# A change to a kernel

A Trainium2 kernel in raw Bass. Each change is traced through the code before it is run; then its result is given, and at the end why.

## The inputs

From the reference program:

~~~python
kernel_name = 'mk_conv_preact_d2_conv_nchw128_a2fc7b'
~~~

The reference program's inputs, by name, type and shape:

~~~text
x: float32 [16, 128, 64, 64]
L0_conv_w_conv: float32 [128, 128, 3, 3]
L0_conv_w_off: float32 [18, 128, 3, 3]
L0_conv_b_off: float32 [18]
L0_conv_w_mask: float32 [9, 128, 3, 3]
L0_conv_b_mask: float32 [9]
L1_conv_ln1_g: float32 [128]
L1_conv_ln1_b: float32 [128]
L1_conv_skip_scale: float32 [128]
L1_conv_skip_scale2: float32 [128]
L1_conv_ln2_g: float32 [128]
L1_conv_ln2_b: float32 [128]
L1_conv_in_proj_w: float32 [512, 128]
L1_conv_conv_w: float32 [256, 1, 3, 3]
L1_conv_conv_b: float32 [256]
L1_conv_x_proj_w: float32 [4, 40, 256]
L1_conv_dt_w: float32 [4, 256, 8]
L1_conv_dt_b: float32 [4, 256]
L1_conv_A_logs: float32 [1024, 16]
L1_conv_Ds: float32 [1024]
L1_conv_out_norm_g: float32 [256]
L1_conv_out_norm_b: float32 [256]
L1_conv_out_proj_w: float32 [128, 256]
L1_conv_cab_w1: float32 [42, 128, 3, 3]
L1_conv_cab_b1: float32 [42]
L1_conv_cab_w2: float32 [128, 42, 3, 3]
L1_conv_cab_b2: float32 [128]
L1_conv_ca_w1: float32 [4, 128, 1, 1]
L1_conv_ca_b1: float32 [4]
L1_conv_ca_w2: float32 [128, 4, 1, 1]
L1_conv_ca_b2: float32 [128]
~~~

## The kernel

This version passes the check below. Parts that the changes do not touch are left out, as marked.

~~~python
import numpy as np
from contextlib import ExitStack
import concourse.bass as bass
from concourse import mybir
from concourse.alu_op_type import AluOpType as ALU
F32 = mybir.dt.float32
I32 = mybir.dt.int32
ACT = mybir.ActivationFunctionType
AXIS = mybir.AxisListType
C = 128
H = W = 64
L = H * W
TAPS = 9
PH = H + 2
TY = H + 1
CELLS = TY * TY
CORNERS = 4
TILE = 128
TILES = L // TILE
GT = 3
GROUPS = TAPS // GT
NOFF = 2 * TAPS + TAPS
ROW = 512
CH = L // ROW
GROUP = 4
EPS = 1e-5
K = 4
N = 16
R = 8
DI = 2 * C
PB = K * N + K * R
PC = K * N
CM = C // 3
HALF = 64
CM2 = HALF + CM
PAIRS = 6
OB = 32
OFFS = 3 * OB
CS = C // 30
PART = 512
PARTS = L // PART
UNITS = K * PARTS
PW = PART // H
EXACT_ZERO = -104.0
LOG_MAX = 85.0
assert TILES == UNITS and PART == ROW
PACK = {}
def _pack(**widths):
    at = 0
    for name, width in widths.items():
        PACK[name] = (at, width)
        at += width
    return at
PACK_N = _pack(ident=128, group=128, woff=3 * OFFS, off_sum=NOFF, wconv=TAPS * C, in_proj=4 * C, proj_b=2 * PB, proj_c=2 * PC,
               out_proj=2 * C, ca1=CS, depthwise=TAPS, fast_rows=K, dt_b=K * 2, d_skip=K * 2,
               conv_b=2, out_g=2, out_b=2, ln1_g=1, ln1_b=1, ln2_g=1, ln2_b=1, skip=1, skip2=1, cab_b2=1, ca_b2=1)
SEED = dict(z_used=2, b_used=1, c_used=1, term_used=2 * N + 1, term_ready=1, t_done=2, t_used=1, conv_done=1, image_done=1,
            oproj_done=1, tiles_done=1)
def build(nc, B, x_in, pack_in, grid_in, boff_in, convw_in, logs_in, dtw_in, cab1_in, cab2_in, ca2_in, cab1b_in, ca1b_in, out):
    ctx = ExitStack()
    with ctx:
        def sb(name, shape, dt=F32):
            return ctx.enter_context(nc.sbuf_tensor(name, shape, dt))
        table = nc.dram_tensor("cell_table", [CELLS, CORNERS * C], F32, kind="Internal").ap()
        table_v = table.rearrange("(y x) (c k) -> x y c k", y=TY, c=CORNERS)
        x1_dram = nc.dram_tensor("x1_dram", [B, C, L], F32, kind="Internal").ap()
        comb_dram = nc.dram_tensor("comb_dram", [C, TAPS * C], F32, kind="Internal").ap()
        pack = sb("pack", [128, PACK_N])
        def wt(name):
            at, width = PACK[name]
            return pack[:, at:at + width]
# ... lines 72 to 78 left out
        one = sb("one", [128, 1])
# ... lines 80 to 89 left out
        fast_i = sb("fast_i", [1, 2], I32)
# ... lines 91 to 99 left out
        XS, PBC, ACC, SCR = 0, 2 * L, 4 * L, 6 * L
        arena = sb("arena", [128, SCR + (2 * 2 * 4 + 2) * PART])
        def carve(at, *shape):
            view = arena[0:shape[0], at:at + int(np.prod(shape[1:]))]
            if len(shape) == 3:
                view = view.rearrange("p (a b) -> p a b", a=shape[1])
            if len(shape) == 4:
                view = view.rearrange("p (a b c) -> p a b c", a=shape[1], b=shape[2])
            return view
# ... lines 109 to 111 left out
        acc = carve(ACC, 128, 2, L)
        scratch = carve(SCR, 128, 4, 4 * PART)
        step_x = carve(SCR + 16 * PART, 128, 2, PART)
        def bufs(par, j):
            s = scratch[:, 2 * par + j, :].rearrange("p (i n) -> p i n", i=4)
            return s[:, 0, :], s[:, 1, :], s[:, 2, :], s[:, 3, :], step_x[:, j, :]
        def both(par):
            s = [scratch[:, 2 * par:2 * par + 2, i * PART:(i + 1) * PART] for i in range(4)]
            return *s, step_x
# ... lines 121 to 149 left out
        psum = ctx.enter_context(nc.psum_tensor("psum", [128, 8, ROW], F32))
        B_BANK, C_BANK, BC_BANK, Z_BANK, T_BANK, V_BANK = 0, 1, 2, 3, 5, 7
        names = """consts loaded logs_ready init_done comb_made stored comb_loaded waits_passed
            x_loaded x_again x1_saved x1_loaded cab_loaded
            stat_in group_mean norm_ready pad_ready trans_done rows_ready rows_zero table_ready
            offt_done offt_zero offt_ready off_ready mask_in mask_exp index_now_set pre_done
            weighted t_done t_used conv_done image_done tiles_done
            gn_in gn_mean gn_scale xg_ready mean_done centred_ready square_ready var_done scale_ready scaled_ready
            ln_ready inner_done inner_ready projected_zero proj_done proj_ready taps_done inner2_ready pb_done pb_copied pc_done pc_copied bc_made
            z_done z_used soft_ready poly_ready step_ready flag_in flag_psum flag_set decay_ready decay_used
            b_done b_used c_done c_used bc_done term_ready term_used
            omean_done ocentred osquare ovar_done oscale oscaled gate_done gate_ready gated oproj_done mixed_init
            mixed_ready hidden_zero hidden_done hidden_ready branch_done branch_ready branch_sum sq_done sq_ready
            se_done se_ready x1_added""".split()
        S = {n: ctx.enter_context(nc.semaphore(n)) for n in names}
        gather_done = [ctx.enter_context(nc.semaphore(f"gather_done_{u}")) for u in range(2)]
        early_done = [ctx.enter_context(nc.semaphore(f"early_done_{i}")) for i in range(2 * GROUPS)]
        flag_of = {"act": nc.scalar.alloc_register("fast_act"), "pool": nc.gpsimd.alloc_register("fast_pool"),
                   "v": nc.vector.alloc_register("fast_v"), "pe": nc.tensor.alloc_register("fast_pe")}
        block = ctx.enter_context(nc.Block())
        padded_v = padded[:, :].rearrange("p (h w) -> p h w", h=PH)
        hidden_v = hidden.rearrange("p (h w) -> p h w", h=PH)
        projected_v = projected.rearrange("p (h w) -> p h w", h=PH)
        def wide(ap):
            return ap.rearrange("p (h w) -> p h w", w=W)
        def piece(ap, q):
            return ap[:, q * ROW:(q + 1) * ROW]
        def inner_rows(ap, q):
            return ap[:, 1 + 8 * q:9 + 8 * q, 1:1 + W]
        def tap_rows(ap, q, n):
            return ap[:, 8 * q + n // 3:8 * q + n // 3 + 8, n % 3:n % 3 + W]
        def part_of(ap, k, c):
            at = c if k < 2 else PARTS - 1 - c
            if k % 2 == 0:
                return ap[:, bass.ds(at * PART, PART)].rearrange("p (h w) -> p h w", w=W)
            return wide(ap)[:, :, bass.ds(at * PW, PW)]
        def local(ap, k):
            return ap.rearrange("p (h w) -> p h w", w=W if k % 2 == 0 else PW)
        def in_scan_order(ap, k):
            v = local(ap, k)
            return v if k % 2 == 0 else v.rearrange("p h w -> p w h")
        def linear(ap):
            return ap.rearrange("p (a b) -> p a b", b=W)
        def part2_of(ap, k, c):
            at = c if k < 2 else PARTS - 1 - c
            if k % 2 == 0:
                return ap[:, :, bass.ds(at * PART, PART)].rearrange("p j (h w) -> p j h w", w=W)
            return ap.rearrange("p j (h w) -> p j h w", w=W)[:, :, :, bass.ds(at * PW, PW)]
        def local2(ap, k):
            return ap.rearrange("p j (h w) -> p j h w", w=W if k % 2 == 0 else PW)
        def in_scan_order2(ap, k):
            v = local2(ap, k)
            return v if k % 2 == 0 else v.rearrange("p j h w -> p j w h")
        def linear2(ap):
            return ap.rearrange("p j (a b) -> p j a b", b=W)
        def spread(bank):
            return psum[:, bank:bank + 1, :].broadcast_to([128, 2, ROW])
        def own_wait(engine):
            engine.sem_inc(S["waits_passed"], 1)
        def walk(engine, unit):
            for k in range(K):
                def pair(h):
                    for par in range(2):
                        c = 2 * h + par
                        last = isinstance(c, int) and c == PARTS - 1
                        unit(k, c, par, (k, c + 1) if not last else (k + 1, 0) if k + 1 < K else None)
                if k == 0:
                    pair(0)
                with engine.Fori(1 if k == 0 else 0, PARTS // 2 - 1) as h:
                    pair(h)
                pair(PARTS // 2 - 1)
        def walk_tiles(engine, tile):
            tile(0, 0, True)
            tile(1, 1, True)
            with engine.Fori(1, TILES // 2 - 1) as h:
                for par in range(2):
                    tile(2 * h + par, par, True)
            tile(TILES - 2, 0, False)
            tile(TILES - 1, 1, False)
        def is_(t, number):
            return isinstance(t, int) and t == number
        def one_image(dram, a):
            return dram[bass.ds(a, 1), :, :].rearrange("b p l -> (b p) l")
        @block.sync
        def _(sp):
# ... lines 235 to 242 left out
            def pre0(a):
                sp.dma_start(x_tmp, one_image(x_in, a)).then_inc(S["x_loaded"], 16)
                sp.dma_start(grid, grid_in).then_inc(S["x_loaded"], 16)
                sp.wait_ge(S["rows_ready"], (a + 1) * 16)
                own_wait(sp)
                sp.wait_ge(S["rows_zero"], a + 1)
                sp.wait_ge(S["tiles_done"], a + SEED["tiles_done"])
                own_wait(sp)
                for dy in range(2):
                    for dx in range(2):
                        sp.dma_start(table_v[:, :, 2 * dy + dx, :],
                                     rows[dx:dx + TY, dy:dy + TY, :]).then_inc(S["table_ready"], 16)
            def layer1(b, with_next):
                sp.wait_ge(S["scaled_ready"], b * 2 * CH + CH)
                own_wait(sp)
                sp.dma_start(comb.rearrange("p t d -> p (t d)"), comb_dram).then_inc(S["comb_loaded"], 16)
                sp.wait_ge(S["tiles_done"], b + 1 + SEED["tiles_done"])
                own_wait(sp)
                sp.dma_start(one_image(x1_dram, b), image[:, :]).then_inc(S["x1_saved"], 16)
                sp.wait_ge(S["x1_saved"], (b + 1) * 16)
                own_wait(sp)
                if with_next:
                    sp.wait_ge(S["xg_ready"], b + 1)
                    own_wait(sp)
                    sp.dma_start(image[:, :], one_image(x_in, b + 1)).then_inc(S["x_again"], 16)
                sp.wait_ge(S["term_used"], (b + 1) * UNITS * 2 * N + SEED["term_used"])
                own_wait(sp)
                sp.wait_ge(S["step_ready"], (b + 1) * UNITS * 2)
                own_wait(sp)
                sp.dma_start(x1, one_image(x1_dram, b)).then_inc(S["x1_loaded"], 16)
                sp.dma_start(cab1, cab1_in).then_inc(S["cab_loaded"], 16)
                sp.dma_start(cab2, cab2_in).then_inc(S["cab_loaded"], 16)
            pre0(0)
            sp.dma_start(image[:, :], one_image(x_in, 0)).then_inc(S["x_again"], 16)
            if B > 1:
                with sp.Fori(0, B - 1) as b:
                    sp.wait_ge(S["pre_done"], 2 * (b + 1))
                    own_wait(sp)
                    sp.wait_ge(S["oproj_done"], b * CH + SEED["oproj_done"])
                    own_wait(sp)
                    pre0(b + 1)
# ... lines 284 to 289 left out
        def _(act):
# ... lines 291 to 293 left out
            def exp_and_log():
                own_wait(act)
                act.preload_act_table_set("natural_log_exp_and_others")
            def inv_sqrt(dst, src, bias, scale=1.0):
                act.activation(dst, src, ACT.Ln, bias=bias, scale=scale)
                act.drain()
                return act.activation(dst, dst, ACT.Exp, scale=-0.5)
            def pixel_rows(a):
                exp_and_log()
                act.wait_ge(S["stat_in"], 2 * a + 2)
                inv_sqrt(stat[:, 3:4], stat[:, 1:2], eps[:, 0:1]).then_inc(S["norm_ready"], 1)
                for q in range(H // 4):
                    act.wait_ge(S["trans_done"], a * 16 + q + 1)
                    act.copy(rows[:, 1 + 4 * q:5 + 4 * q, :],
                             psum[0:PH, 2 + q % 2, :].rearrange("p (r k) -> p r k", r=4)).then_inc(S["rows_ready"], 1)
                act.wait_ge(S["offt_zero"], a + 1)
            def offsets(a, q):
                act.wait_ge(S["offt_done"], a * CH + q + 1)
                for i in range(3):
                    at = slice(i * OB, (i + 1) * OB)
                    to, of = (slice(1, W), slice(0, W), slice(0, W - 1))[i], (slice(0, W - 1), slice(0, W), slice(1, W))[i]
                    last = act.activation(wide(piece(offsets_t[at, :], q))[:, :, to], wide(psum[at, 4 + q % 2, :])[:, :, of],
                                          ACT.Identity, bias=boff[at, 0:1])
                last.then_inc(S["offt_ready"], 1)
            def mask_exp(a):
                act.wait_ge(S["mask_in"], a + 1)
                act.activation(mask, mask, ACT.Exp, scale=-1.0).then_inc(S["mask_exp"], 1)
            def evacuate(a, t, m):
                tile = a * TILES + t
                act.wait_ge(S["t_done"], tile * GROUPS + m + 1 + SEED["t_done"])
                if m == 0:
                    act.wait_ge(S["conv_done"], tile + SEED["conv_done"])
                act.copy(samples_t[:, m * GT:(m + 1) * GT, :],
                         psum[:, T_BANK + m % 2, 0:GT * TILE].rearrange("p (n k) -> p n k", n=GT)).then_inc(S["t_used"], 1)
            def soft(b, k, c, par, j):
                unit = (b * K + k) * PARTS + c
                e, l, sq, r, u = bufs(par, j)
                bias = wt("dt_b")[:, 2 * k + j:2 * k + j + 1]
                act.wait_ge(S["z_done"], 2 * unit + j + 1)
                act.wait_ge(S["term_used"], 2 * N * (unit - 1) + SEED["term_used"])
                act.activation(e, psum[:, Z_BANK + j, :], ACT.Abs, bias=bias)
                act.activation(r, psum[:, Z_BANK + j, :], ACT.Relu, bias=bias).then_inc(S["z_used"], 1)
                act.drain()
                act.activation(e, e, ACT.Exp, scale=-1.0)
                act.drain()
                act.activation(l, e, ACT.Ln, bias=one[:, 0:1])
                act.activation(sq, e, ACT.Square, scale=float(0.5 ** 0.5)).then_inc(S["soft_ready"], 1)
            def layer1(b, with_next):
                if with_next:
                    pixel_rows(b + 1)
                else:
                    exp_and_log()
                act.wait_ge(S["gn_in"], 2 * b + 2)
                inv_sqrt(gn[:, 3:4], gn[:, 1:2], eps[:, 0:1]).then_inc(S["gn_scale"], 1)
                def layer_norm(which, src, bias):
                    base = b * 2 * CH + which * CH
                    def into_padded(q):
                        act.wait_ge(S["scaled_ready"], base + q + 1)
                        act.activation(inner_rows(padded_v, q), wide(piece(src, q)), ACT.Identity,
                                       bias=bias).then_inc(S["ln_ready"], 1)
                    for s in range(CH + 2):
                        if s < CH:
                            act.wait_ge(S["centred_ready"], base + s + 1)
                            act.activation(squares[:, s % 2, :], piece(src, s), ACT.Square).then_inc(S["square_ready"], 1)
                        if 1 <= s <= CH:
                            act.wait_ge(S["var_done"], base + s)
# ... lines 360 to 388 left out
                def unit_of(k, c, par, after):
                    unit = (b * K + k) * PARTS + c
                    t = k * PARTS + c
                    if with_next:
                        evacuate(b + 1, t, 0)
                    def decays(step, n, j):
                        e, l, sq, r, u = bufs(par, j)
                        act.wait_ge(S["step_ready"], 2 * unit + j + 1)
                        if not isinstance(step, int):
                            act.wait_ge(S["decay_used"], 2 * (unit * N + step) + j - 1)
                        act.activation(linear(e), in_scan_order(r, k), ACT.Exp, scale=decay[:, 2 * k + j, n]).then_inc(S["decay_ready"], 1)
                    for j in range(2):
                        decays(0, slice(0, 1), j)
                    if after:
                        soft(b, *after, 1 - par, 0)
                    if with_next:
                        evacuate(b + 1, t, 1)
                    if after:
                        soft(b, *after, 1 - par, 1)
                    act.wait_ge(S["flag_set"], unit + 1)
                    own_wait(act)
                    act.load(flag_of["act"], fast_i[0:1, par:par + 1])
                    with act.If_eq(flag_of["act"], DI):
                        act.drain().then_inc(S["decay_ready"], 2 * (N - 1))
                    with act.Else():
                        with act.Fori(1, N) as n:
                            for j in range(2):
                                decays(n, bass.ds(n, 1), j)
                    if with_next:
                        evacuate(b + 1, t, 2)
# ... lines 419 to 463 left out
            def prologue_tile(t, par, more):
                for m in range(GROUPS):
                    evacuate(0, t, m)
# ... lines 467 to 474 left out
        def _(pool):
# ... lines 476 to 482 left out
            def pre0(a):
                pool.memset(rows[:, 0:1, :], 0.0)
                pool.memset(rows[:, PH - 1:PH, :], 0.0).then_inc(S["rows_zero"], 1)
                pool.drain()
                pool.memset(wide(offsets_t[0:OB, :])[:, :, 0:1], 0.0)
                pool.drain()
                pool.memset(wide(offsets_t[2 * OB:3 * OB, :])[:, :, W - 1:W], 0.0).then_inc(S["offt_zero"], 1)
            def gather(a, t, par, m):
                if m == 0:
                    pool.wait_ge(S["index_now_set"], a * TILES + t + 1)
                    own_wait(pool)
                u = (par + m) % 2
                pool.wait_ge(S["t_done"], (a * TILES + t) * GROUPS + m - 1 + SEED["t_done"])
                own_wait(pool)
                for n in range(GT):
                    at = m * GT + n
                    pool.indirect_dma_start(gathered[:, u, n, :], None, table,
                                            bass.IndirectOffsetOnAxis(ap=index_now[:, par, at:at + 1], axis=0)
                                            ).then_inc(gather_done[u], 16)
            def first_gathers(a):
                pool.wait_ge(S["pre_done"], 2 * (a + 1))
                own_wait(pool)
                pool.wait_ge(S["table_ready"], (a + 1) * 64)
                own_wait(pool)
                for m in range(2):
                    gather(a, 0, 0, m)
            def poly(b, k, c, par, j):
                unit = (b * K + k) * PARTS + c
                e, l, sq, r, u = bufs(par, j)
                pool.wait_ge(S["soft_ready"], 2 * unit + j + 1)
                pool.tensor_sub(sq, e, sq).then_inc(S["poly_ready"], 1)
            def layer1(b, with_next):
                def unit_of(k, c, par, after):
                    unit = (b * K + k) * PARTS + c
                    t = k * PARTS + c
                    more = with_next and after
                    if with_next:
                        gather(b + 1, t, par, 2)
                    if more:
                        gather(b + 1, t + 1, 1 - par, 0)
                    if after:
                        for j in range(2):
                            poly(b, *after, 1 - par, j)
                    if more:
                        gather(b + 1, t + 1, 1 - par, 1)
                    def sums(step, j):
                        e, l, sq, r, u = bufs(par, j)
                        pool.wait_ge(S["term_ready"], 2 * (unit * N + step) + j + 1 + SEED["term_ready"])
                        own_wait(pool)
                        to = part_of(acc[:, j, :], k, c)
                        pool.tensor_add(to, to, local(sq, k)).then_inc(S["term_used"], 1)
                    pool.wait_ge(S["flag_set"], unit + 1)
                    own_wait(pool)
                    for j in range(2):
                        sums(0, j)
                    pool.load(flag_of["pool"], fast_i[0:1, par:par + 1])
                    with pool.If_eq(flag_of["pool"], DI):
                        pool.drain().then_inc(S["term_used"], 2 * (N - 1))
                    with pool.Else():
                        with pool.Fori(1, N) as n:
                            for j in range(2):
                                sums(n, j)
                pool.wait_ge(S["off_ready"], (b + 2 if with_next else b + 1) * 2)
                own_wait(pool)
                pool.wait_ge(S["stored"], 16 * (b + 1))
                own_wait(pool)
                for edge in (projected_v[:, 0:1, :], projected_v[:, PH - 1:PH, :], projected_v[:, :, 0:1]):
                    pool.memset(edge, 0.0)
                    pool.drain()
                pool.memset(projected_v[:, :, PH - 1:PH], 0.0).then_inc(S["projected_zero"], 1)
                if with_next:
                    first_gathers(b + 1)
                for j in range(2):
                    poly(b, 0, 0, 0, j)
                walk(pool, unit_of)
                pool.wait_ge(S["gated"], (b + 1) * CH)
                own_wait(pool)
                pool.memset(hidden, 0.0).then_inc(S["hidden_zero"], 1)
            pool.wait_ge(S["stored"], 16)
            pre0(0)
            def gather_early(t, par):
                pool.wait_ge(S["index_now_set"], t + 1)
                own_wait(pool)
                for m in range(GROUPS):
                    if not isinstance(t, int):
                        pool.wait_ge(S["t_done"], (t - 2) * GROUPS + m + 1 + SEED["t_done"])
                        own_wait(pool)
                    u = par * GROUPS + m
# ... lines 571 to 582 left out
            if B > 1:
                with pool.Fori(0, B - 1) as b:
                    pool.wait_ge(S["tiles_done"], b + 1 + SEED["tiles_done"])
                    own_wait(pool)
                    pool.wait_ge(S["stored"], 16 * (b + 1))
# ... lines 588 to 592 left out
        def _(v):
# ... lines 594 to 620 left out
            def norm0(a):
                v.wait_ge(S["x_loaded"], 32 * (a + 1))
                group_norm(x_tmp, stat, a, "stat_in", "group_mean")
                v.wait_ge(S["norm_ready"], a + 1)
                v.tensor_scalar(padded_v[:, 1:1 + H, 1:1 + W], wide(x_tmp), stat[:, 0:1], stat[:, 3:4],
                                ALU.subtract, ALU.mult).then_inc(S["pad_ready"], 1)
# ... lines 627 to 672 left out
            def indices(t, par):
                v.tensor_copy(index_now[:, par, :], index[:, bass.ds(t * TAPS, TAPS)]).then_inc(S["index_now_set"], 1)
            def weigh(a, t, par, m):
                u = (par + m) % 2
                v.wait_ge(gather_done[u], 16 * GT * (((a - 1) * TILES + t - par) * GROUPS // 2 + (GROUPS * par + m) // 2 + 1))
                own_wait(v)
                corners = gathered[:, u, :, :].rearrange("p n (c k) -> p (n c) k", k=C)
                w4 = weight4[:, bass.ds(t * TAPS + m * GT, GT), :].rearrange("p n (c o) -> p (n c) o", o=1)
                v.tensor_mul(corners, corners, w4.broadcast_to([128, GT * CORNERS, C])).then_inc(S["weighted"], 1)
            def add_tile(a, t):
                tile = a * TILES + t
                v.wait_ge(S["conv_done"], tile + 1 + SEED["conv_done"])
                own_wait(v)
                at = bass.ds(t * TILE, TILE)
                v.tensor_add(image[:, at], image[:, at], psum[:, V_BANK, 0:TILE]).then_inc(S["image_done"], 1)
            def layer1(b, with_next):
# ... lines 689 to 697 left out
                def layer_norm(which, src, dst, g):
                    base = b * 2 * CH + which * CH
                    for s in range(CH + 1):
                        if s < CH:
                            v.wait_ge(S["mean_done"], base + s + 1)
                            v.tensor_sub(piece(dst, s), piece(src, s), psum[:, s % 2, :]).then_inc(S["centred_ready"], 1)
                        if s >= 1:
                            v.wait_ge(S["scale_ready"], base + s)
                            v.scalar_tensor_tensor(piece(dst, s - 1), piece(dst, s - 1), g, scales[:, (s - 1) % 2, :],
                                                   ALU.mult, ALU.mult).then_inc(S["scaled_ready"], 1)
                layer_norm(0, normed, centred, wt("ln1_g"))
                if with_next:
# ... lines 710 to 725 left out
                def unit_of(k, c, par, after):
                    unit = (b * K + k) * PARTS + c
                    t = k * PARTS + c
                    if with_next:
                        if after:
                            indices(t + 1, 1 - par)
                        weigh(b + 1, t, par, 0)
                    e2, l2, sq2, r2, u2 = both(par)
                    v.wait_ge(S["poly_ready"], 2 * unit + 2)
                    v.tensor_max(sq2, sq2, l2)
                    v.drain()
                    for j in range(2):
                        e, l, sq, r, u = bufs(par, j)
                        v.tensor_tensor_reduce(out=r, in0=r, in1=sq, scale=1.0, scalar=3.0e38, op0=ALU.add, op1=ALU.min,
                                               accum_out=least[:, j:j + 1]).then_inc(S["step_ready"], 1)
                    v.drain()
                    v.tensor_mul(fast[:, :], least[:, :], decay_max[:, 2 * k:2 * k + 2])
                    v.tensor_mul(local2(u2, k), local2(r2, k), part2_of(inner_x, k, c))
                    v.drain()
                    v.tensor_scalar(fast[:, :], fast[:, :], EXACT_ZERO, None, ALU.is_lt).then_inc(S["flag_in"], 1)
                    if with_next:
                        if not is_(t, 0):
                            add_tile(b + 1, t - 1)
                        weigh(b + 1, t, par, 1)
                    def scans(step, n):
                        at = unit * N + step
                        first = isinstance(step, int)
                        v.wait_ge(S["b_done"], at + 1)
                        v.tensor_mul(linear2(l2), in_scan_order2(u2, k), in_scan_order2(spread(B_BANK), k)).then_inc(S["b_used"], 1)
                        v.drain()
                        for j in range(2):
                            e, l, sq, r, u = bufs(par, j)
                            o = slice(None) if k < 2 else slice(None, None, -1)
                            v.wait_ge(S["decay_ready"], 2 * at + j + 1)
                            if not first:
                                own_wait(v)
                            v.tensor_tensor_scan(l[:, o], e[:, o], l[:, o], state[:, j, n], ALU.mult, ALU.add).then_inc(S["decay_used"], 1)
                        v.drain()
                        v.wait_ge(S["c_done"], at + 1)
                        own_wait(v)
                        v.tensor_copy(state[:, :, n], l2[:, :, PART - 1:PART] if k < 2 else l2[:, :, 0:1])
                        if not first:
                            v.wait_ge(S["term_used"], 2 * at + SEED["term_used"])
                        last = v.tensor_mul(in_scan_order2(sq2, k), linear2(l2), in_scan_order2(spread(C_BANK), k))
                        last.then_inc(S["c_used"] if first else S["term_ready"], 2)
                        if not first:
                            v.drain().then_inc(S["c_used"], 2)
                    scans(0, slice(0, 1))
                    v.wait_ge(S["flag_psum"], unit + 1)
                    v.tensor_copy(fast_i[:, par:par + 1], psum[0:1, V_BANK, 0:1]).then_inc(S["flag_set"], 1)
                    if with_next:
                        weigh(b + 1, t, par, 2)
                    v.wait_ge(S["flag_set"], unit + 1)
                    own_wait(v)
                    v.load(flag_of["v"], fast_i[0:1, par:par + 1])
                    v.wait_ge(S["bc_done"], unit + 1)
                    own_wait(v)
                    with v.If_eq(flag_of["v"], DI):
                        v.drain().then_inc(S["b_used"], N - 1)
                        v.drain().then_inc(S["c_used"], 2 * (N - 1))
                        v.drain().then_inc(S["decay_used"], 2 * (N - 1))
                        v.tensor_mul(l2, u2, spread(BC_BANK))
                        v.drain()
                        v.tensor_add(sq2, sq2, l2).then_inc(S["term_ready"], 2)
                        v.drain().then_inc(S["term_ready"], 2 * (N - 1))
                    with v.Else():
                        v.drain().then_inc(S["term_ready"], 2)
                        with v.Fori(1, N) as n:
                            scans(n, bass.ds(n, 1))
                    if after is None or after[0] != k:
                        v.memset(state[:, :, :], 0.0)
                        v.drain()
                v.memset(state[:, :, :], 0.0)
                v.drain()
                if with_next:
                    v.wait_ge(S["x_again"], (b + 2) * 16)
                    own_wait(v)
                walk(v, unit_of)
                if with_next:
                    add_tile(b + 1, TILES - 1)
                    v.drain().then_inc(S["tiles_done"], 1)
                v.wait_ge(S["term_used"], 2 * (b + 1) * UNITS * N + SEED["term_used"])
                for s in range(CH + 1):
                    if s < CH:
                        v.wait_ge(S["omean_done"], b * CH + s + 1)
                        for j in range(2):
                            last = v.scalar_tensor_tensor(piece(acc[:, j, :], s), psum[:, s % 2, :], -0.5, piece(acc[:, j, :], s), ALU.mult, ALU.add)
                        last.then_inc(S["ocentred"], 1)
# ... lines 814 to 827 left out
                for q in range(CH):
                    v.wait_ge(S["oproj_done"], b * CH + q + 1 + SEED["oproj_done"])
                    v.tensor_add(piece(mixed, q), piece(mixed, q), psum[:, 6 + q % 2, :]).then_inc(S["mixed_ready"], 1)
                layer_norm(1, mixed, centred2, wt("ln2_g"))
# ... lines 832 to 841 left out
            def weigh_early(t, par, m):
                u = par * GROUPS + m
                v.wait_ge(early_done[u], 8 * GT * (t - par + 2))
                own_wait(v)
                corners = early[:, u, :].rearrange("p (n k) -> p n k", k=C)
                w4 = weight4[:, bass.ds(t * TAPS + m * GT, GT), :].rearrange("p n (c o) -> p (n c) o", o=1)
                v.tensor_mul(corners, corners, w4.broadcast_to([128, GT * CORNERS, C])).then_inc(S["weighted"], 1)
            def prologue_tile(t, par, more):
                weigh_early(t, par, 0)
                weigh_early(t, par, 1)
                if not is_(t, 0):
                    add_tile(0, t - 1)
                weigh_early(t, par, 2)
                if more:
                    indices(t + 2, par)
# ... lines 857 to 865 left out
        def _(pe):
            pe.wait_ge(S["loaded"], 16 * 8)
            pe.wait_ge(S["consts"], 1)
            def pixel_rows(a):
                pe.wait_ge(S["stat_in"], 2 * a + 1)
                pe.matmul(psum[:, 7, 0:2], wt("group"), stat[:, 0:2], start=True, stop=True).then_inc(S["group_mean"], 1)
                pe.wait_ge(S["pad_ready"], a + 1)
                for q in range(H // 4):
                    if q >= 2:
                        pe.wait_ge(S["rows_ready"], a * 16 + q - 1)
                    for r in range(4):
                        y = 1 + 4 * q + r
                        last = pe.transpose(psum[0:PH, 2 + q % 2, r * C:(r + 1) * C], padded[:, y * PH:(y + 1) * PH], ident)
                    last.then_inc(S["trans_done"], 1)
            def offsets(a, q):
                if q >= 2:
                    pe.wait_ge(S["offt_ready"], a * CH + q - 1)
                for y in range(3):
                    last = pe.matmul(psum[0:OFFS, 4 + q % 2, :], wt("woff")[:, y * OFFS:(y + 1) * OFFS],
                                     tap_rows(padded_v, q, 3 * y + 1), start=y == 0, stop=y == 2)
                last.then_inc(S["offt_done"], 1)
            def offset_pixels(a):
                for t in range(TILES):
                    if t % 4 == 0:
                        pe.wait_ge(S["offt_ready"], a * CH + t // 4 + 1)
                        own_wait(pe)
                    last = pe.matmul(psum[:, t // 16, (t % 16) * NOFF:(t % 16 + 1) * NOFF], offsets_t[:, t * TILE:(t + 1) * TILE],
                                     wt("off_sum")[0:OFFS, :], start=True, stop=True)
                    if t % 16 == 15:
                        last.then_inc(S["off_ready"], 1)
            def turn(a, t, par, m, corners=None):
                corners = gathered[:, (par + m) % 2, :, :].rearrange("p n k -> p (n k)") if corners is None else corners
                group = (a * TILES + t) * GROUPS + m
                pe.wait_ge(S["weighted"], group + 1)
                own_wait(pe)
                pe.wait_ge(S["t_used"], group - (m > 0) + SEED["t_used"])
                own_wait(pe)
                for n in range(GT):
                    for q in range(CORNERS):
                        last = pe.matmul(psum[:, T_BANK + m % 2, n * TILE:(n + 1) * TILE],
                                         corners[:, (n * CORNERS + q) * C:(n * CORNERS + q + 1) * C], ident,
                                         start=q == 0, stop=q == CORNERS - 1)
                last.then_inc(S["t_done"], 1)
            def convolve(a, t):
                tile = a * TILES + t
                pe.wait_ge(S["t_used"], (tile + 1) * GROUPS + SEED["t_used"])
                pe.wait_ge(S["image_done"], tile + SEED["image_done"])
                for n in range(TAPS):
                    last = pe.matmul(psum[:, V_BANK, 0:TILE], wt("wconv")[:, n * C:(n + 1) * C], samples_t[:, n, :],
                                     start=n == 0, stop=n == TAPS - 1)
                last.then_inc(S["conv_done"], 1)
            def step_sizes(b, k, c, halves=range(2)):
                unit = (b * K + k) * PARTS + c
                for j in halves:
                    pe.wait_ge(S["z_used"], 2 * unit + j - 1 + SEED["z_used"])
                    own_wait(pe)
                    pe.matmul(psum[:, Z_BANK + j, :], dtw[:, k * DI + j * C:k * DI + (j + 1) * C],
                              part_of(proj_b, k, c), start=True, stop=True).then_inc(S["z_done"], 1)
            def layer1(b, with_next):
# ... lines 925 to 980 left out
                def unit_of(k, c, par, after):
                    unit = (b * K + k) * PARTS + c
                    def row_of(n):
                        return ident[0:PC, k * N + n:k * N + n + 1].broadcast_to([PC, 128])
                    def spread_b(step, n):
                        pe.wait_ge(S["b_used"], unit * N + step + SEED["b_used"])
                        own_wait(pe)
                        pe.matmul(psum[:, B_BANK, :], row_of(n), part_of(proj_b[0:PC, :], k, c), start=True, stop=True).then_inc(S["b_done"], 1)
                    def spread_c(step, n):
                        pe.wait_ge(S["c_used"], 2 * (unit * N + step) + SEED["c_used"])
                        own_wait(pe)
                        pe.matmul(psum[:, C_BANK, :], row_of(n), part_of(proj_c[0:PC, :], k, c), start=True, stop=True).then_inc(S["c_done"], 1)
                    t = k * PARTS + c
                    spread_b(0, 0)
                    if with_next:
                        if not is_(t, 0):
                            convolve(b + 1, t - 1)
                        turn(b + 1, t, par, 0)
                    spread_c(0, 0)
                    pe.wait_ge(S["term_ready"], 2 * unit * N + SEED["term_ready"])
                    own_wait(pe)
                    pe.matmul(psum[:, BC_BANK, :], wt("fast_rows")[:, k:k + 1].broadcast_to([128, 128]),
                              part_of(proj_c, k, c), start=True, stop=True).then_inc(S["bc_done"], 1)
                    if after:
                        step_sizes(b, *after, [0])
                    if with_next and not is_(t, 0):
                        pe.wait_ge(S["image_done"], (b + 1) * TILES + t + SEED["image_done"])
                        own_wait(pe)
                    pe.wait_ge(S["flag_in"], unit + 1)
                    for j in range(2):
                        last = pe.matmul(psum[0:1, V_BANK, 0:1], one[:, 0:1], fast[:, j:j + 1], start=j == 0, stop=j == 1)
                    last.then_inc(S["flag_psum"], 1)
                    if with_next:
                        turn(b + 1, t, par, 1)
                    if after:
                        step_sizes(b, *after, [1])
                    if with_next:
                        turn(b + 1, t, par, 2)
                    pe.wait_ge(S["flag_set"], unit + 1)
                    own_wait(pe)
                    pe.load(flag_of["pe"], fast_i[0:1, par:par + 1])
                    with pe.If_eq(flag_of["pe"], DI):
                        pe.drain().then_inc(S["b_done"], N - 1)
                        pe.drain().then_inc(S["c_done"], N - 1)
                    with pe.Else():
                        for n in range(1, N):
                            spread_b(n, n)
                            spread_c(n, n)
                step_sizes(b, 0, 0)
                walk(pe, unit_of)
                if with_next:
                    pe.wait_ge(S["flag_set"], (b + 1) * UNITS)
                    own_wait(pe)
                    convolve(b + 1, TILES - 1)
                pe.wait_ge(S["term_used"], 2 * (b + 1) * UNITS * N + SEED["term_used"])
                for s in range(CH + 1):
                    if s < CH:
                        if s >= 2:
                            pe.wait_ge(S["ocentred"], b * CH + s - 1)
                        for j in range(2):
                            last = pe.matmul(psum[:, s % 2, :], mean_c[:, :], piece(acc[:, j, :], s), start=j == 0, stop=j == 1)
# ... lines 1042 to 1049 left out
                if with_next:
                    pe.wait_ge(S["image_done"], (b + 2) * TILES + SEED["image_done"])
                for q in range(CH):
                    for j in range(2):
# ... lines 1054 to 1093 left out
            def prologue_tile(t, par, more):
                turn(0, t, par, 0, early[:, par * GROUPS, :])
                if not is_(t, 0):
                    convolve(0, t - 1)
                turn(0, t, par, 1, early[:, par * GROUPS + 1, :])
                turn(0, t, par, 2, early[:, par * GROUPS + 2, :])
# ... lines 1100 to 1118 left out
    def halves(m):
        return m.reshape(m.shape[0], 2, C).transpose(2, 1, 0).reshape(C, -1)
# ... lines 1121 to 1160 left out
def kernel(**inputs):
    import concourse.bacc as bacc
    from concourse.bass_utils import run_bass_kernel_spmd
    nc = bacc.Bacc("TRN2", target_bir_lowering=False, num_devices=1)
    arrays = layout(inputs)
    B = arrays["x"].shape[0]
    args = [nc.dram_tensor("in_" + k, v.shape, mybir.dt.from_np(v.dtype), kind="ExternalInput").ap() for k, v in arrays.items()]
    out = nc.dram_tensor("out0", (B, C, L), F32, kind="ExternalOutput").ap()
    build(nc, B, *args, out)
    r = run_bass_kernel_spmd(nc, [{"in_" + k: v for k, v in arrays.items()}], core_ids=[0])
    return r.results[0]["out0"].reshape(B, C, H, W)
~~~

## The check

Each version is built for the chip and then run in the instruction-level simulator with its race detector on. The run must end, and the outputs must be finite and agree with the reference within bounds. A version can fail by a data race, a semaphore race, a deadlock, NaN or inf, wrong values, a read of memory that it has not written, or a refusal by the build. The simulator fills memory that was never written with NaN and refuses most reads of bytes that still belong to an earlier tile.

## Change 1, to the kernel above

~~~diff
--- before.py
+++ after.py
@@ -54,7 +54,7 @@
 PACK_N = _pack(ident=128, group=128, woff=3 * OFFS, off_sum=NOFF, wconv=TAPS * C, in_proj=4 * C, proj_b=2 * PB, proj_c=2 * PC,
                out_proj=2 * C, ca1=CS, depthwise=TAPS, fast_rows=K, dt_b=K * 2, d_skip=K * 2,
                conv_b=2, out_g=2, out_b=2, ln1_g=1, ln1_b=1, ln2_g=1, ln2_b=1, skip=1, skip2=1, cab_b2=1, ca_b2=1)
-SEED = dict(z_used=2, b_used=1, c_used=1, term_used=2 * N + 1, term_ready=1, t_done=2, t_used=1, conv_done=1, image_done=1,
+SEED = dict(z_used=2, b_used=1, c_used=1, bc_used=1, unit_done=2, t_done=2, t_used=1, conv_done=1, image_done=1,
             oproj_done=1, tiles_done=1)
 def build(nc, B, x_in, pack_in, grid_in, boff_in, convw_in, logs_in, dtw_in, cab1_in, cab2_in, ca2_in, cab1b_in, ca1b_in, out):
     ctx = ExitStack()
@@ -156,15 +156,15 @@
             weighted t_done t_used conv_done image_done tiles_done
             gn_in gn_mean gn_scale xg_ready mean_done centred_ready square_ready var_done scale_ready scaled_ready
             ln_ready inner_done inner_ready projected_zero proj_done proj_ready taps_done inner2_ready pb_done pb_copied pc_done pc_copied bc_made
-            z_done z_used soft_ready poly_ready step_ready flag_in flag_psum flag_set decay_ready decay_used
-            b_done b_used c_done c_used bc_done term_ready term_used
+            z_done z_used soft_ready step_ready flag_in flag_psum flag_set decay_ready decay_used
+            b_done b_used c_done c_used bc_done bc_used unit_done
             omean_done ocentred osquare ovar_done oscale oscaled gate_done gate_ready gated oproj_done mixed_init
             mixed_ready hidden_zero hidden_done hidden_ready branch_done branch_ready branch_sum sq_done sq_ready
             se_done se_ready x1_added""".split()
         S = {n: ctx.enter_context(nc.semaphore(n)) for n in names}
         gather_done = [ctx.enter_context(nc.semaphore(f"gather_done_{u}")) for u in range(2)]
         early_done = [ctx.enter_context(nc.semaphore(f"early_done_{i}")) for i in range(2 * GROUPS)]
-        flag_of = {"act": nc.scalar.alloc_register("fast_act"), "pool": nc.gpsimd.alloc_register("fast_pool"),
+        flag_of = {"act": nc.scalar.alloc_register("fast_act"),
                    "v": nc.vector.alloc_register("fast_v"), "pe": nc.tensor.alloc_register("fast_pe")}
         block = ctx.enter_context(nc.Block())
         padded_v = padded[:, :].rearrange("p (h w) -> p h w", h=PH)
@@ -265,9 +265,7 @@
                     sp.wait_ge(S["xg_ready"], b + 1)
                     own_wait(sp)
                     sp.dma_start(image[:, :], one_image(x_in, b + 1)).then_inc(S["x_again"], 16)
-                sp.wait_ge(S["term_used"], (b + 1) * UNITS * 2 * N + SEED["term_used"])
-                own_wait(sp)
-                sp.wait_ge(S["step_ready"], (b + 1) * UNITS * 2)
+                sp.wait_ge(S["unit_done"], (b + 1) * UNITS + SEED["unit_done"])
                 own_wait(sp)
                 sp.dma_start(x1, one_image(x1_dram, b)).then_inc(S["x1_loaded"], 16)
                 sp.dma_start(cab1, cab1_in).then_inc(S["cab_loaded"], 16)
@@ -330,14 +328,13 @@
                 e, l, sq, r, u = bufs(par, j)
                 bias = wt("dt_b")[:, 2 * k + j:2 * k + j + 1]
                 act.wait_ge(S["z_done"], 2 * unit + j + 1)
-                act.wait_ge(S["term_used"], 2 * N * (unit - 1) + SEED["term_used"])
+                act.wait_ge(S["unit_done"], unit - 1 + SEED["unit_done"])
                 act.activation(e, psum[:, Z_BANK + j, :], ACT.Abs, bias=bias)
                 act.activation(r, psum[:, Z_BANK + j, :], ACT.Relu, bias=bias).then_inc(S["z_used"], 1)
                 act.drain()
                 act.activation(e, e, ACT.Exp, scale=-1.0)
                 act.drain()
-                act.activation(l, e, ACT.Ln, bias=one[:, 0:1])
-                act.activation(sq, e, ACT.Square, scale=float(0.5 ** 0.5)).then_inc(S["soft_ready"], 1)
+                act.activation(l, e, ACT.Ln, bias=one[:, 0:1]).then_inc(S["soft_ready"], 1)
             def layer1(b, with_next):
                 if with_next:
                     pixel_rows(b + 1)
@@ -506,42 +503,13 @@
                 own_wait(pool)
                 for m in range(2):
                     gather(a, 0, 0, m)
-            def poly(b, k, c, par, j):
-                unit = (b * K + k) * PARTS + c
-                e, l, sq, r, u = bufs(par, j)
-                pool.wait_ge(S["soft_ready"], 2 * unit + j + 1)
-                pool.tensor_sub(sq, e, sq).then_inc(S["poly_ready"], 1)
             def layer1(b, with_next):
                 def unit_of(k, c, par, after):
-                    unit = (b * K + k) * PARTS + c
                     t = k * PARTS + c
-                    more = with_next and after
-                    if with_next:
-                        gather(b + 1, t, par, 2)
-                    if more:
+                    gather(b + 1, t, par, 2)
+                    if after:
                         gather(b + 1, t + 1, 1 - par, 0)
-                    if after:
-                        for j in range(2):
-                            poly(b, *after, 1 - par, j)
-                    if more:
                         gather(b + 1, t + 1, 1 - par, 1)
-                    def sums(step, j):
-                        e, l, sq, r, u = bufs(par, j)
-                        pool.wait_ge(S["term_ready"], 2 * (unit * N + step) + j + 1 + SEED["term_ready"])
-                        own_wait(pool)
-                        to = part_of(acc[:, j, :], k, c)
-                        pool.tensor_add(to, to, local(sq, k)).then_inc(S["term_used"], 1)
-                    pool.wait_ge(S["flag_set"], unit + 1)
-                    own_wait(pool)
-                    for j in range(2):
-                        sums(0, j)
-                    pool.load(flag_of["pool"], fast_i[0:1, par:par + 1])
-                    with pool.If_eq(flag_of["pool"], DI):
-                        pool.drain().then_inc(S["term_used"], 2 * (N - 1))
-                    with pool.Else():
-                        with pool.Fori(1, N) as n:
-                            for j in range(2):
-                                sums(n, j)
                 pool.wait_ge(S["off_ready"], (b + 2 if with_next else b + 1) * 2)
                 own_wait(pool)
                 pool.wait_ge(S["stored"], 16 * (b + 1))
@@ -552,9 +520,8 @@
                 pool.memset(projected_v[:, :, PH - 1:PH], 0.0).then_inc(S["projected_zero"], 1)
                 if with_next:
                     first_gathers(b + 1)
-                for j in range(2):
-                    poly(b, 0, 0, 0, j)
-                walk(pool, unit_of)
+                if with_next:
+                    walk(pool, unit_of)
                 pool.wait_ge(S["gated"], (b + 1) * CH)
                 own_wait(pool)
                 pool.memset(hidden, 0.0).then_inc(S["hidden_zero"], 1)
@@ -731,8 +698,10 @@
                             indices(t + 1, 1 - par)
                         weigh(b + 1, t, par, 0)
                     e2, l2, sq2, r2, u2 = both(par)
-                    v.wait_ge(S["poly_ready"], 2 * unit + 2)
-                    v.tensor_max(sq2, sq2, l2)
+                    v.wait_ge(S["soft_ready"], 2 * unit + 2)
+                    v.scalar_tensor_tensor(sq2, e2, -2.0, e2, ALU.add, ALU.mult)
+                    v.drain()
+                    v.scalar_tensor_tensor(sq2, sq2, -0.5, l2, ALU.mult, ALU.max)
                     v.drain()
                     for j in range(2):
                         e, l, sq, r, u = bufs(par, j)
@@ -764,17 +733,18 @@
                         v.wait_ge(S["c_done"], at + 1)
                         own_wait(v)
                         v.tensor_copy(state[:, :, n], l2[:, :, PART - 1:PART] if k < 2 else l2[:, :, 0:1])
-                        if not first:
-                            v.wait_ge(S["term_used"], 2 * at + SEED["term_used"])
-                        last = v.tensor_mul(in_scan_order2(sq2, k), linear2(l2), in_scan_order2(spread(C_BANK), k))
-                        last.then_inc(S["c_used"] if first else S["term_ready"], 2)
-                        if not first:
-                            v.drain().then_inc(S["c_used"], 2)
+                        v.tensor_mul(in_scan_order2(sq2, k), linear2(l2), in_scan_order2(spread(C_BANK), k)).then_inc(S["c_used"], 2)
+                    def sums(term):
+                        to = part2_of(acc, k, c)
+                        v.tensor_add(to, to, local2(term, k))
                     scans(0, slice(0, 1))
                     v.wait_ge(S["flag_psum"], unit + 1)
                     v.tensor_copy(fast_i[:, par:par + 1], psum[0:1, V_BANK, 0:1]).then_inc(S["flag_set"], 1)
                     if with_next:
                         weigh(b + 1, t, par, 2)
+                    else:
+                        v.drain()
+                    sums(sq2)
                     v.wait_ge(S["flag_set"], unit + 1)
                     own_wait(v)
                     v.load(flag_of["v"], fast_i[0:1, par:par + 1])
@@ -784,14 +754,18 @@
                         v.drain().then_inc(S["b_used"], N - 1)
                         v.drain().then_inc(S["c_used"], 2 * (N - 1))
                         v.drain().then_inc(S["decay_used"], 2 * (N - 1))
-                        v.tensor_mul(l2, u2, spread(BC_BANK))
+                        v.tensor_mul(l2, u2, spread(BC_BANK)).then_inc(S["bc_used"], 1)
                         v.drain()
-                        v.tensor_add(sq2, sq2, l2).then_inc(S["term_ready"], 2)
-                        v.drain().then_inc(S["term_ready"], 2 * (N - 1))
+                        sums(l2)
+                        v.drain().then_inc(S["unit_done"], 1)
                     with v.Else():
-                        v.drain().then_inc(S["term_ready"], 2)
+                        v.drain().then_inc(S["bc_used"], 1)
                         with v.Fori(1, N) as n:
                             scans(n, bass.ds(n, 1))
+                            v.drain()
+                            sums(sq2)
+                            v.drain()
+                        v.drain().then_inc(S["unit_done"], 1)
                     if after is None or after[0] != k:
                         v.memset(state[:, :, :], 0.0)
                         v.drain()
@@ -804,7 +778,6 @@
                 if with_next:
                     add_tile(b + 1, TILES - 1)
                     v.drain().then_inc(S["tiles_done"], 1)
-                v.wait_ge(S["term_used"], 2 * (b + 1) * UNITS * N + SEED["term_used"])
                 for s in range(CH + 1):
                     if s < CH:
                         v.wait_ge(S["omean_done"], b * CH + s + 1)
@@ -997,7 +970,7 @@
                             convolve(b + 1, t - 1)
                         turn(b + 1, t, par, 0)
                     spread_c(0, 0)
-                    pe.wait_ge(S["term_ready"], 2 * unit * N + SEED["term_ready"])
+                    pe.wait_ge(S["bc_used"], unit + SEED["bc_used"])
                     own_wait(pe)
                     pe.matmul(psum[:, BC_BANK, :], wt("fast_rows")[:, k:k + 1].broadcast_to([128, 128]),
                               part_of(proj_c, k, c), start=True, stop=True).then_inc(S["bc_done"], 1)
@@ -1032,7 +1005,7 @@
                     pe.wait_ge(S["flag_set"], (b + 1) * UNITS)
                     own_wait(pe)
                     convolve(b + 1, TILES - 1)
-                pe.wait_ge(S["term_used"], 2 * (b + 1) * UNITS * N + SEED["term_used"])
+                pe.wait_ge(S["unit_done"], (b + 1) * UNITS + SEED["unit_done"])
                 for s in range(CH + 1):
                     if s < CH:
                         if s >= 2:
~~~

### Trace

1. The hunks, in order.
   - SEED: `term_used` and `term_ready` go; `bc_used=1` and `unit_done=2` come.
   - Names: `poly_ready`, `term_ready`, `term_used` go; `bc_used`, `unit_done` come; the pool flag register goes.
   - sync `layer1`: two waits become one on `unit_done`.
   - `soft`: it waits on `unit_done`; Square into `sq` goes; `soft_ready` moves to the Ln.
   - pool: `poly`, `sums` and the flag load go; the walk is gathers only, under `with_next`.
   - vector start of unit: two `scalar_tensor_tensor` build `sq2`.
   - vector `scans`: one multiply into `sq2`, increment of `c_used` by 2; new `sums` into `acc`.
   - vector branches: `bc_used` and `unit_done` increments, `sums(l2)` or `sums(sq2)`.
   - vector tail: the `term_used` wait goes.
   - tensor: BC_BANK waits on `bc_used`; the output mean waits on `unit_done`.

2. Seeds. Where the seeds are issued is left out; the other SEED names depend on the same unseen lines. With seeds, `unit_done` is 2+u after u units and `bc_used` is 1+u. Both branches of a unit increment each exactly once: the fast one through the multiply and a drain, the slow one through two drains. All the printed increments are on the vector engine, so beyond the seed no other engine's printed increment can satisfy a unit's wait.

3. `soft` for unit u waits `unit - 1 + SEED["unit_done"]` = u+1, so u-1 units (0 to u-2) are finished. Unit 2 needs 3: unit 0 done, the last user of the same parity. Unit 0 needs 1 and unit 1 needs 2, both met by the seed. A last unit 31 needs 32: units 0 to 29. The old target 2N(u-1)+2N+1 meant the same number of units. The increment stands on a drain after the last `sums`, so reads of `l2` and `sq2` are over.

4. Does the start of a unit read finished data? `soft_ready` reaches 2u+2 after both Ln instructions. `r` and `e` were finished by drains ahead of each Ln. The vector engine computes (e-2)·e, drains, then max(-0.5·that, l) = max(e - e²/2, l). The old form was e - (√0.5·e)², then max with l, so the value agrees. Operands are SBUF fp32 tensors of [128,2,512] with immediates. Can ACT overwrite `e` too soon? Its `decays(0)` waits on `step_ready`, raised after two drains that follow the read of `e2`.

5. Semaphore counts in `scans`. Step 0 gives `c_used` 2; the fast branch adds 2(N-1)=30, or each slow step gives 2. Total 32 a unit either way. `spread_c` at step s of unit u waits 2(16u+s)+1: first trip 1 (seed), step 1 gives 3 = 1+2, and unit 1 gives 33. The multiply carrying the increment is the last read of C_BANK, so PE may overwrite. `b_used` and `decay_used` are unchanged.

6. BC_BANK. PE waits for u+1, met after unit u-1's branch. Fast: the increment is on `v.tensor_mul(l2, u2, spread(BC_BANK))`, the only reader. Slow: nobody reads it, and the branch is entered after the `bc_done` wait. Unit 0 passes on the seed. The wait comes earlier than before, but the following matmuls keep their own waits (`z_used`, `image_done`, `flag_in`). No cycle: unit u's `bc_used` needs `bc_done` and `flag_psum` of u, and PE waits for it at unit u+1.

7. `sums` operands. `part2_of(acc, k, c)` has the shape of `part2_of(inner_x, k, c)`, which a passing `tensor_mul` already takes with `local2` partners: [128,2,8,64] for even k, [128,2,64,8] for odd. For k=2, c=0, `at` is 7 in both the step input and the sum. `sq2` is written through `in_scan_order2`, hence held in local order; `l2` in the fast branch is u2·BC, local too. So both terms land in their cells. The fast branch previously added sq2+l2; now it adds them one after the other, a rounding difference.

8. Is `sq2` complete when `sums(sq2)` reads it? After the multiply come `v.tensor_copy(fast_i...)` and then, with `with_next`, `weigh(b + 1, t, par, 2)`, otherwise a drain. The drain closes the last image. In the other images there is no drain and no semaphore from the multiply back to this add: `flag_psum` and `gather_done` do not depend on `c_used`. Between write and read lie the small copy and a multiply over 12·128 = 1536 elements per partition. The Trainium skill's VectorE page says a same-engine read after a write is unsafe back to back, and that one intervening DVE instruction removes the staleness. Two stand here, one longer than the 1024-element producer. So by the measured behaviour the data are there; a detector that accepts only drains or semaphores would object. This remains the weakest spot.

9. Read and write of `acc` across sums: the first add is followed by a drain in both branches before the next add; each slow step has `v.drain()`, `sums(sq2)`, `v.drain()`. The drain also stands between reading `sq2` and the next `scans` writing it. In the fast branch `l2` is rewritten after three drains. At the unit's end the `unit_done` drain precedes the next unit. The code that first fills `acc` is left out.

10. The removed vector wait at the tail: the first acc update waits on `omean_done`, from matmuls behind PE's `unit_done` wait for all units. The last one needs (b+1)·32+2, reached after the 32nd unit's drain. Banks 0 and 1 are then free of vector reads, since `b_used` and `c_used` reads precede that drain.

11. Sync loads `x1` and the cab weights after the same `unit_done`. Remaining readers of the arena: ACT reads `r` and writes `e` before `decay_ready`, which the scans consume; PE's `proj_b` and `proj_c` reads end before `b_done`, `c_done` and `bc_done`, all waited on by the vector engine. So the single wait covers what the two did.

12. Pool now runs ahead. `gather(t+1, 1-par, 0)` uses slot 1-par, last used by tile t group 1; its wait is 3(t+1)-1+2, so that turn is done. Group 1 of t+1 uses slot par, last used by t group 2, and waits for 3(t+1) turns. `index_now` is protected by `index_now_set`; its rewriting for t+1 follows `weigh` of t-1 group 2. Deadlock? Gather t group 2 needs turn t group 0, which needs `weigh` group 0, already issued, and the evacuations of tile t-1. No wait looks ahead. With `with_next` false the walk is skipped, so `gather(b + 1...)` is never issued for a missing image.

13. `fast_i` reuse: unit u+2 overwrites slot par. ACT loads unit u's flag before producing `soft_ready` for u+2, and PE loads it before `flag_psum` of u+2. Pool no longer reads it.

14. Weighing: counts, parity, layout and tail waits close. The riskiest access is `sums(sq2)` behind `weigh` with no drain; the copy and the long multiply between close it by the cited measurement, though a stricter detector could call it a race. The forecast is a pass, with that race as the main alternative.

Verdict before the run: it passes the check (chance of passing: 66 in 100).

### Result

The version failed with a data race.

~~~text
RaceCondition: Single-core race (core 0)
READ(arena) without proper synchronization with prior op WRITE(arena) which is DVE instruction #375, but this READ is only synchronized with DVE instructions through #373.
Prior Instruction I-6013 : DVE TensorTensor out=[dt.float32@arena_set+25600:[[33792, 128], [2048, 2], [1, 512]]] in=[dt.float32@arena_set+25088:[[33792, 128], [2048, 2], [1, 512]], dt.float32@psum_set+512:[[4096, 128], [0, 2], [1, 512]]] op=AluOpType.mult  update:S[c_used]+=2
Current Instruction I-6025 : DVE TensorTensor out=[dt.float32@arena_set+16384:[[33792, 128], [4096, 2], [1, 512]]] in=[dt.float32@arena_set+16384:[[33792, 128], [4096, 2], [1, 512]], dt.float32@arena_set+25600:[[33792, 128], [2048, 2], [1, 512]]] op=AluOpType.add 
~~~

## Trying a fix

Step 8 found it: with `with_next` true, I-6025, the `sums(sq2)` add, reads arena+25600 while ordered only through DVE #373; I-6013, the C_BANK multiply, is #375. The `else:` omits the drain there. The add needs one in every image.

~~~diff
--- before.py
+++ after.py
@@ -743,6 +743,5 @@
                     if with_next:
                         weigh(b + 1, t, par, 2)
-                    else:
-                        v.drain()
+                    v.drain()
                     sums(sq2)
                     v.wait_ge(S["flag_set"], unit + 1)
~~~

The drain now stands between the multiply and the add in every image, so the reported read follows a finished write. It changes no semaphore count and waits on nothing from another engine, so it adds no deadlock. The slow loop and the fast branch already drain before their sums. What remains is a second fault hidden behind this first stop, perhaps in the gathers that now run ahead or at an unprinted neighbour of `acc`; the printed waits cover both. Chance of passing: 85 in 100.

The patched version passed the check.

The pass confirms that the unconditional `v.drain()` cures the reported fault. The forecast's remark that waits cover an unprinted neighbour of `acc` guesses at left-out lines. The check ran the patched version in the simulator, not on a chip.

## Why change 1 failed

The deciding rule, shown by the message and by the pass with the drain: for this detector neither program order nor intervening instructions order a vector read after a vector write; a drain between them does, as does a wait on a semaphore that is raised once the write is done. Before the change, Pool's `sums` waited on `term_ready`, raised once `sq2` was written. On a chip, the Trainium skill's VectorE page reports the staleness gone after one intervening DVE op, and two stand here, so likely only the checker objects.

The trace in hindsight. Step 8 went wrong. It reached the very pair and wrote "there is no drain and no semaphore from the multiply back to this add", then closed it with the chip's measurement that one intervening DVE instruction suffices. That measurement concerns stale data on silicon; the check is a race detector, and the assumption that it credits intervening instructions was never tested. Step 14 repeated the closure, though both named the stricter detector as a risk.

The printed code pointed the other way. The change itself puts `v.drain()` in the `else:`, where the small copy still intervenes, and again before `sums(sq2)` in the slow loop. The `own_wait(v)` inside `weigh` follows a wait on `gather_done`, which proves nothing about the multiply.

The counts in steps 2, 3, 5, 6 and 10 hold on recount, and the patched version passed without touching any of them.

To carry over. When a vector instruction reads what an earlier vector instruction wrote, as after a sum moves here from Pool, look on each branch for a drain between the two or a wait on a semaphore that is raised once the write is done; other vector instructions in between do not satisfy this race detector, whatever was measured on the chip.
